# A change to a kernel

A Trainium2 kernel in Tile. Each change is traced through the code before it is run; then its result is given, and at the end why.

## The inputs

From the reference program:

~~~python
kernel_name = 'mk_conv_preact_d1_conv_nchw256_8b64b0'
def setup_inputs(seed: int = 0):
    np.random.seed(seed)
    _w = jnp.asarray
    def _rec_inputs():
        import jax
        import jax.numpy as jnp
        _gk = jax.random.key(seed)
        x = 7.22e-05 + 1 * jax.random.normal(jax.random.fold_in(_gk, 1), (32, 256, 32, 32), jnp.float32)
        return x
    x = _rec_inputs()
    def _L0_conv_setup():
        import jax, jax.numpy as jnp
        import numpy as np
        N_HEADS = 8
        EMBED_C = 256
        OUT_C = 256
        MASK_CENTER = True
        def _to_multihead(t):
            B, C, S = t.shape
            return jnp.transpose(t.reshape(B, N_HEADS, C // N_HEADS, S), (0, 1, 3, 2))
        key = jax.random.key(seed)
        ks = jax.random.split(key, 5)
        B, C, H, W = (32, 256, 32, 32)
        x = jax.random.normal(ks[0], (B, C, H, W), dtype=jnp.float32)
        s = 1.0 / np.sqrt(C)
        q_w = jax.random.normal(ks[1], (EMBED_C, C), dtype=jnp.float32) * s
        q_b = jax.random.normal(ks[2], (EMBED_C,), dtype=jnp.float32) * s
        kv_w = jax.random.normal(ks[3], (EMBED_C + OUT_C, C), dtype=jnp.float32) * s
        kv_b = jax.random.normal(ks[4], (EMBED_C + OUT_C,), dtype=jnp.float32) * s
        return {'x': x, 'q_w': q_w, 'q_b': q_b, 'kv_w': kv_w, 'kv_b': kv_b}
    _L0_conv_all = _L0_conv_setup()
    _L0_conv_in = {k: v for k, v in _L0_conv_all.items() if k in ('q_w', 'q_b', 'kv_w', 'kv_b', )}
    del _L0_conv_all
    return {
        "x": x,
        "L0_conv_q_w": _L0_conv_in["q_w"],
        "L0_conv_q_b": _L0_conv_in["q_b"],
        "L0_conv_kv_w": _L0_conv_in["kv_w"],
        "L0_conv_kv_b": _L0_conv_in["kv_b"],
    }
~~~

## The kernel

This version passes the check below. Parts that the changes do not touch are left out, as marked.

~~~python
import math
from contextlib import ExitStack
import concourse.bass as bass
import concourse.tile as tile
from concourse import mybir
from concourse.masks import make_identity
from concourse._compat import with_exitstack
F32 = mybir.dt.float32
I32 = mybir.dt.int32
AF = mybir.ActivationFunctionType
ALU = mybir.AluOpType
AX = mybir.AxisListType
ENG = mybir.EngineType
PSUM = bass.MemoryType.PSUM
P = 128
HD = 32
CPG = 8
HALF = 512
MASKED = -10000.0
LOWEST = -1.0e30
SUM_MIN = 1.0e-20
SUM_MAX = 1.0e20
HALFBANK = HALF // 2
SHORT = 3 * P
ROW = 64
KEYS = 64
# ... lines 27 to 36 left out
):
    nc = tc.nc
    B, C, H, W = x.shape
    S = H * W
    NG = C // P
    NB = S // P
    NH = S // HALF
    BPH = HALF // P
    SCALE = 1.0 / math.sqrt(HD)
    const = ctx.enter_context(tc.tile_pool(name="const", bufs=1))
    x_in = x.rearrange("b (g p) h w -> b p g (h w)", p=P)
    x_out = out.rearrange("b (g p) h w -> b p g (h w)", p=P)
    ident = const.tile([P, P], F32, name="ident")
    make_identity(nc, ident)
    ones = const.tile([P, 1], F32, name="ones")
    nc.gpsimd.memset(ones, 1.0)
    power = const.tile([P, NG], F32, name="power")
    nc.gpsimd.memset(power, -0.5)
    pick = const.tile([P, HD], F32, name="pick")
    nc.gpsimd.memset(pick, 1.0)
    avg = const.tile([P, P // CPG, CPG], F32, name="avg")
# ... lines 58 to 67 left out
    in_range = const.tile([P, ROW], F32, name="in_range")
    nc.gpsimd.memset(in_range, 1.0)
    inv_last = const.tile([P, 4, HALF // HD], F32, name="inv_last")
    place = const.tile([P, 1], mybir.dt.uint32, name="place")
    nc.gpsimd.iota(place, pattern=[[0, 1]], base=0, channel_multiplier=1)
    group_of = const.tile([P, 1], mybir.dt.uint32, name="group_of")
    nc.vector.tensor_scalar(group_of, place, 3, None, ALU.logical_shift_right)
    eps = const.tile([P, 1], F32, name="eps")
    nc.gpsimd.memset(eps, 1e-5)
    wT = const.tile([P, NG, 3 * C], F32, name="wT")
    qk_bias = const.tile([P, 2, NG], F32, name="qk_bias")
    v_bias_col = const.tile([P, NG], F32, name="v_bias_col")
    def unshifted():
        live = {}
        bank_free = [tc.alloc_semaphore(f"bank_free_{k}") for k in range(2)]
        begun = tc.alloc_semaphore("begun")
        xpool = tc.alloc_tile_pool(name="xpool", bufs=4)
        def load_part(b, g, cols):
            if (g, cols.start) == (0, 0):
                live["x", b] = xpool.tile([P, NG, S], F32, tag="x", name=f"x_{b}")
            nc.sync.dma_start(out=live["x", b][:, g, cols], in_=x_in[b, :, g, cols])
        def load(b):
            width = S if b else HALF
            for g in range(NG):
                for at in range(0, S, width):
                    load_part(b, g, slice(at, at + width))
        load(0)
        work = tc.alloc_tile_pool(name="work", bufs=2)
        qkpool = tc.alloc_tile_pool(name="qkpool", bufs=2)
        epool = tc.alloc_tile_pool(name="epool", bufs=3)
        small = tc.alloc_tile_pool(name="small", bufs=2)
        dram = tc.alloc_tile_pool(name="dram", bufs=2, space=bass.MemoryType.DRAM)
        ps_s = tc.alloc_tile_pool(name="ps_s", bufs=2, space=PSUM)
        ps_t = tc.alloc_tile_pool(name="ps_t", bufs=1, space=PSUM)
        ps_o = tc.alloc_tile_pool(name="ps_o", bufs=1, space=PSUM)
        pools = [xpool, work, qkpool, epool, small, dram, ps_s, ps_t, ps_o]
        def lone(name):
            return ps_o.tile([P, HALF], F32, tag="acc", name=name)
        def room(name):
            at = live.pop("room", None)
            if at is None:
                at = ps_s.tile([P, 2, HALF], F32, tag="sT", name=name)
                live["room"] = at
                return at[:, 0, :]
            return at[:, 1, :]
        def load_weights(junk):
            arrived = live["arrived"] = tc.alloc_semaphore("arrived")
            nc.scalar.activation(junk, live["x", 0][:, 0, HALF : HALF + 1], AF.Identity)
            nc.scalar.sem_inc(arrived, 1)
            nc.sync.wait_ge(arrived, 1)
            for n, w in enumerate((q_w, kv_w[0:C], kv_w[C : 2 * C])):
                live["wn", n] = epool.tile([P, 4, SHORT], F32, tag=f"eh{n}", bufs=1, name=f"wn_{n}")[:, :NG, :C]
                nc.sync.dma_start(out=live["wn", n], in_=w.rearrange("(o p) c -> p o c", p=P))
            nc.sync.dma_start(out=qk_bias[:, 0, :], in_=q_b.rearrange("(g p) -> p g", p=P))
            nc.sync.dma_start(out=qk_bias[:, 1, :], in_=kv_b[0:C].rearrange("(g p) -> p g", p=P))
            nc.sync.dma_start(out=v_bias_col, in_=kv_b[C : 2 * C].rearrange("(g p) -> p g", p=P))
        def turn_weights(n):
            wn = live["wn", n]
            pt = ps_s.tile([P, 2, HALF], F32, tag="sT", name=f"wt_{n}")
            for cc in range(NG):
                for o in range(NG):
                    nc.tensor.transpose(pt[:, cc, o * P : (o + 1) * P], wn[:, o, cc * P : (cc + 1) * P], ident)
            nc.scalar.copy(wT[:, :, n * C : (n + 1) * C], pt[:, :, :C])
        def keep_busy(n, width=P):
            pt = ps_s.tile([P, 2, HALF], F32, tag="sT", name="busy")
            for _ in range(n):
                nc.tensor.matmul(pt[:width, 0, :width], lhsT=ident[:, :width], rhs=ident[:, :width], start=True, stop=True)
        def product(out, lhsT, rhs, start=True, stop=True, more=1):
            for c in range(P // HD):
                part, n = slice(HD * c, HD * (c + 1)), more if c == 0 else 1
                width = rhs.shape[-1] // n
                for k in range(n):
                    cols = slice(k * width, (k + 1) * width)
                    nc.tensor.matmul(
                        out[part, cols], lhsT=lhsT[:, part], rhs=rhs[:, cols], start=start, stop=stop, skip_group_check=True
                    )
        def blocks(tokens, s, turned=False):
            of = tokens.rearrange("p (n t) -> p n t", t=P)[:, s::2, :]
            return of[:, :, ::-1] if turned else of
        def norm_channels(b, g):
            if g == 0:
                live["mv", b] = small.tile([P, NG, 2], F32, tag="mv", name=f"mv_{b}")
                live["st", b] = small.tile([P, NG, NH * 6], F32, tag="st", bufs=1, name=f"st_{b}")
            st = live["st", b][:, g, :].rearrange("p (c s) -> p c s", c=NH)
            for c in range(NH):
                nc.vector.bn_stats(st[:, c, :], live["x", b][:, g, c * HALF : (c + 1) * HALF])
            if b == 0:
                nc.vector.bn_aggr(live["mv", b][:, g, :], st)
        def norm_gather(b):
            n = NH * 6
            each = live["each", b] = dram.tile([P, NG * n], F32, tag="st", name=f"each_{b}")
            nc.sync.dma_start(out=each, in_=live.pop(("st", b)).rearrange("p g s -> p (g s)"))
        def norm_spread(b):
            n = NH * 6
            eight = small.tile([P, HALF], F32, tag="turned", bufs=1, name=f"eight_{b}")[:, : CPG * NG * n]
            live["eight", b] = eight.rearrange("p (c g s) -> p c g s", c=CPG, g=NG)
            nc.gpsimd.indirect_dma_start(
                eight, None, live["each", b].rearrange("(m c) s -> m (c s)", c=CPG),
                bass.IndirectOffsetOnAxis(ap=group_of[:, 0:1], axis=0),
            )
        def norm_groups(b):
            for g in range(NG):
                nc.vector.bn_aggr(live["mv", b][:, g, :], live["eight", b][:, :, g, :])
            mv = live["mv", b]
            live["minus_mean", b] = small.tile([P, NG], F32, tag="mean", name=f"mean_{b}")
            nc.vector.tensor_scalar(live["minus_mean", b], mv[:, :, 0], -1.0, None, ALU.mult)
            live["rstd", b] = small.tile([P, NG], F32, tag="rstd", name=f"rstd_{b}")
            nc.vector.tensor_scalar(live["rstd", b], mv[:, :, 1], 1e-5, None, ALU.add)
        def norm_mean(b):
            mv = live["mv", b]
            pm = lone(f"pm_{b}")
            product(pm[:, :NG], avg, mv[:, :, 0])
            live["dev", b] = small.tile([P, NG], F32, tag="dev", bufs=1, name=f"dev_{b}")
            nc.vector.tensor_sub(live["dev", b], mv[:, :, 0], pm[:, :NG])
            mean = small.tile([P, NG], F32, tag="mean", name=f"mean_{b}")
            nc.scalar.activation(mean, pm[:, :NG], AF.Identity, scale=-1.0)
            live["minus_mean", b] = mean
        def norm_deviation(b):
            mv, dev = live["mv", b], live["dev", b]
            nc.vector.tensor_mul(dev, dev, dev)
            nc.vector.tensor_add(dev, dev, mv[:, :, 1])
        def norm_variance(b):
            pv = lone(f"pv_{b}")
            product(pv[:, :NG], avg, live.pop(("dev", b)))
            rstd = small.tile([P, NG], F32, tag="rstd", name=f"rstd_{b}")
            live["rstd", b] = rstd
            nc.vector.tensor_scalar_add(rstd, pv[:, :NG], 1e-5)
        def norm_rstd(b):
            rstd = live["rstd", b]
            nc.gpsimd.tensor_tensor(rstd, rstd, power, ALU.pow)
            if b == 0:
                return
            live["shift", b] = small.tile([P, NG], F32, tag="shift", name=f"shift_{b}")
            nc.gpsimd.tensor_tensor(live["shift", b], live["minus_mean", b], rstd, ALU.mult)
        def norm_apply(b, hf, g, which=(0, 1)):
            if (g, which[0]) == (0, 0):
                live["xn", b, hf] = work.tile([P, NG, HALF], F32, tag="xn", bufs=2, name=f"xn_{b}_{hf}")
            xn, xt = live["xn", b, hf][:, g, :], live["x", b][:, g, hf * HALF : (hf + 1) * HALF]
            rstd = live["rstd", b][:, g : g + 1]
            for s in which:
                to, of = blocks(xn, s), blocks(xt, s, s == 1)
                if (b, hf, s) == (0, 0, 1):
                    nc.scalar.activation(to, live["less_mean"][:, g], AF.Identity, scale=rstd)
                elif b == 0:
                    nc.vector.tensor_scalar(to, of, live["minus_mean", b][:, g : g + 1], rstd, ALU.add, ALU.mult)
                else:
                    nc.scalar.activation(to, of, AF.Identity, bias=live["shift", b][:, g : g + 1], scale=rstd)
        def project_qk(b, g, n, hf, bank=room):
            key = ("qk"[n], b, g)
            if hf == 0:
                live[key] = qkpool.tile([P, S], F32, tag="qk"[n], name=f"{'qk'[n]}_{b}_{g}")
# ... lines 219 to 228 left out
        def project_v(b, n, bank=room):
            if n == 0:
                live["v", b] = work.tile([P, NB, C], F32, tag="v", name=f"v_{b}")
            pp = bank(f"ppv_{b}_{n}").rearrange("p (s c) -> p s c", c=C)
            hf, at = divmod(2 * n * P, HALF)
            for s in range(2):
                tokens = slice(at + s * P, at + (s + 1) * P)
                for cc in range(NG):
                    product(
                        pp[:, s, :], live["xn", b, hf][:, cc, tokens], wT[:, cc, 2 * C : 3 * C], start=cc == 0, stop=cc == NG - 1,
                    )
            nc.scalar.copy(live["v", b][:, 2 * n : 2 * n + 2, :], pp)
        def projections(b):
            def qk(n, g, hf, *bank):
                return lambda: project_qk(b, g, n, hf, *bank)
            def v(n, *bank):
                return lambda: project_v(b, n, *bank)
            early = [lone] if b == 0 else []
            return [
                qk(0, 0, 0, *early), qk(1, 0, 0), qk(0, 0, 1, *early), v(0, *early), qk(1, 0, 1), qk(0, 1, 0, lone),
                qk(1, 1, 0), v(1), v(2), v(3), qk(0, 1, 1), qk(1, 1, 1, lone),
            ]
        def both(label, kb, first, width, at=0):
            return [(label, c, at, kb, first, width) for c in (0, KEYS)]
        def row(kb, blocks, more=()):
            return [
                ("o", 0, 0, kb + 1, (kb + 1) * P, KEYS), ("o", KEYS, 0, kb + 1, (kb + 1) * P, P),
                ("e", 0, KEYS, kb, kb * P, blocks * P),
                ("e", KEYS, P, kb, kb * P + KEYS, blocks * P - KEYS),
            ] + list(more)
# ... lines 259 to 272 left out
        def program(i):
            named = pieces(i)
            order, waits = [], 0
            for word in VISITS[i][4].split():
                if word == "W":
                    order.append(waits)
                    waits += 1
                else:
# ... lines 281 to 299 left out
            return order, ends, begin
        def score(b, g, to, op):
            j, c, _, at, kb, first, width = op
            rows = slice(HD * j, HD * (j + 1))
            return nc.tensor.matmul(
                to[c : c + KEYS, at : at + width], lhsT=live["k", b, g][rows, kb * P + c : kb * P + c + KEYS],
                rhs=live["q", b, g][rows, first : first + width], start=True, stop=True, skip_group_check=True,
            )
        def select(to, of, odd):
            nc.gpsimd.affine_select(
                out=to, in_=of, pattern=[[0, 4], [(1, -1)[odd], P]], compare_op=ALU.is_gt, fill=0.0, base=0,
                channel_multiplier=(-1, 1)[odd],
            )
        def mask(b, g, i):
            e, eh = live["e", b, g, "L", i], live["e", b, g, "H", i]
            if i == 0:
                select(e[:, :, :P], e[:, :, :P], 0)
                nc.gpsimd.memset(e[0:1, :, 0:1], 1.0)
                select(eh[:, :, :P], eh[:, :, :P], 1)
            elif i < 4:
                square = epool.tile([P, 4, 2 * P], F32, tag="d", bufs=3, name=f"diagonal_{b}_{g}_{i}")
                live["e", b, g, "D", i] = square
                for s in range(2):
                    select(square[:, :, s * P : (s + 1) * P], eh[:, :, (1 - s) * KEYS : (3 - s) * KEYS], s)
        def scores(b, v):
# ... lines 325 to 329 left out
            e = epool.tile([P, 4, HALF], F32, tag="e0" if i < 2 else "e", bufs=4 if i < 2 else 3, name=f"e_{name}")
            eh = epool.tile([P, 4, SHORT], F32, tag=f"eh{(b * N + v) % 3}", bufs=1, name=f"eh_{name}")
            heads = [sooner, [j for j in range(4) if j not in sooner]]
            banks = [ps_s.tile([P, 2, HALF], F32, tag="sT", name=f"sT_{name}_{a}") for a in range(2)]
            tri = ps_t.tile([P, 3 * HALF], F32, tag="tri", name=f"tri_{name}")
# ... lines 335 to 370 left out
        def tile_of(b, g, at):
            kind, i, cols = at
            return live["e", b, g, kind, i][:, :, cols]
        def values(b, v, part):
            g, i = divmod(v, len(VISITS))
            hf, *parts = PRODUCTS[i]
            total = sum(map(len, parts))
            for n, (at, kb, of) in enumerate(parts[part], part * len(parts[0])):
                first, last = FIRST[hf] == i and n == 0, LAST[hf] == i and n == total - 1
                if first:
                    live["acc"] = lone(f"acc_{b}_{g}_{hf}")
                acc, e = live["acc"], tile_of(b, g, at)
                for j in range(4):
                    h = 4 * g + j
                    nc.tensor.matmul(
                        acc[HD * j : HD * (j + 1), of], lhsT=live["v", b][:, kb, h * HD : (h + 1) * HD],
                        rhs=e[:, j, :], start=first, stop=last, skip_group_check=True,
                    )
            if part and LAST[hf] == i:
                if (b, g, hf) == (B - 1, NG - 1, NH - 1):
                    live["num", b, NH * g + hf] = acc
                else:
                    num = work.tile([P, HALF], F32, tag="num", bufs=8, name=f"num_{b}_{g}_{hf}")
                    nc.scalar.copy(num, acc)
                    live["num", b, NH * g + hf] = num
        def add_keys(b, v):
            g, i = divmod(v, len(VISITS))
            for to, at in ADDS[i]:
                to = tile_of(b, g, to)
                nc.vector.tensor_add(to, to, tile_of(b, g, at))
            hf = PRODUCTS[i][0]
            if LAST[hf] == i:
                live["sum", b, g, hf] = live["e", b, g, "L", hf]
        def fold(b, n, rows):
            total = live["sum", b, *divmod(n, NH)]
            if (n, rows) == (1, HD):
                nc.gpsimd.drain()
            if (n, rows) == (1, 2 * HD):
                nc.gpsimd.wait_ge(begun, b + 1)
            nc.gpsimd.dma_start(out=total[:rows], in_=total[rows : 2 * rows], accum_op=ALU.add)
        def stack(b, n):
            if n == 0:
                live["folded", b] = work.tile([P, 4, HALF], F32, tag="folded", bufs=1, name=f"folded_{b}")
            total = live.pop(("sum", b, *divmod(n, NH)))
            nc.sync.dma_start(out=live["folded", b][n * HD : (n + 1) * HD], in_=total[:HD])
        def sum_folded(b, heads):
            if heads.start == 0:
                live["rows", b] = small.tile([P, ROW], F32, tag="rows", name=f"rows_{b}")
            for j in heads:
                turned = small.tile([P, HALF], F32, tag="turned", bufs=1, name=f"turned_{b}_{j}")
                nc.vector.transpose(turned, live["folded", b][:, j, :])
                nc.vector.tensor_reduce(
                    live["rows", b][:, j * HALF // HD : (j + 1) * HALF // HD],
                    turned.rearrange("p (k r) -> p k r", r=HD), AX.X, ALU.add,
                )
        def sum_keys(pd, e, of, start=True, stop=True):
            for j in range(4):
                nc.tensor.matmul(
                    pd[HD * j : HD * (j + 1), of], lhsT=pick, rhs=e[:, j, :],
                    start=start, stop=stop, skip_group_check=True,
                )
        def sums(n, parts, more=True):
            start = ("pd", n) not in live
            if start:
                live["pd", n] = room(f"pd_{n}")
            for k, (at, of) in enumerate(parts):
                sum_keys(
                    live["pd", n], tile_of(B - 1, n // NH, at), of, start and k == 0, k == len(parts) - 1 and not more
                )
            if n == 3:
                live["den", n] = live["pd", n]
            elif not more:
                live["den", n] = small.tile([P, HALF], F32, tag="den", bufs=2, name=f"den_{n}")
                nc.scalar.copy(live["den", n], live["pd", n])
        def check(rows, least, most):
            nc.vector.scalar_tensor_tensor(in_range, rows, least, in_range, ALU.is_ge, ALU.mult)
            nc.vector.scalar_tensor_tensor(in_range, rows, most, in_range, ALU.is_le, ALU.mult)
        def invert(b):
            rows = live["rows", b]
            if b == B - 2:
                check(rows, SUM_MIN, SUM_MAX)
            inv = small.tile([P, ROW], F32, tag="inv", name=f"inv_{b}")
            nc.vector.reciprocal(inv, rows)
            turned = small.tile([P, ROW], F32, tag="inv_turned", name=f"inv_turned_{b}")
            nc.vector.transpose(turned, inv)
            if "inverses" not in live:
                live["inverses"] = dram.tile([B - 1, 2, 4, 2, HALF], F32, tag="inv", bufs=1, name="inverses")
            spread = live["spread", b] = live["inverses"][b]
            nc.sync.dma_start(
                out=spread.rearrange("a n j (m c) -> (n j m) a c", c=HD), in_=turned.rearrange("p (a c) -> p a c", a=2),
            )
        def gather_inverses():
            n = (B - 2) * ROW
            live["gathered"] = xpool.tile([P, NG, S], F32, tag="x", name="gathered").rearrange("p g s -> p (g s)")[:, :n]
            nc.sync.dma_start(
                out=live["gathered"],
                in_=live["inverses"][: B - 2].rearrange("b a n j q -> (b a n j q)").rearrange("(p c) -> p c", p=P),
            )
        def check_gathered():
            inv = live["gathered"]
            held = xpool.tile([P, NG, S], F32, tag="x", name="held").rearrange("p g s -> p (g s)")[:, : (B - 2) * ROW]
            nc.vector.tensor_scalar(held, inv, 1.0 / SUM_MAX, None, ALU.is_ge)
            nc.vector.scalar_tensor_tensor(held, inv, 1.0 / SUM_MIN, held, ALU.is_le, ALU.mult)
            nc.vector.tensor_reduce(in_range, held.rearrange("p (b k) -> p k b", k=ROW), AX.X, ALU.min)
        def with_scores(ahead=0):
            v = live["visit"]
            more = [n for i in range(v + 1, v + 1 + ahead) for n in PROGRAMS[i % len(VISITS)][1].values()]
            nc.sync.wait_ge(bank_free[0], live["free", 0] + more.count(0))
        def spread_inverses(b, h):
            if h == 0:
                live["rb", b] = work.tile([P, 4, HALF], F32, tag="rb", bufs=1, name=f"rb_{b}")
            nc.sync.dma_start(
                out=live["rb", b][h * HD : (h + 1) * HD],
                in_=live["spread", b][h // 2, :, h % 2, :].unsqueeze(0).broadcast_to([HD, 4, HALF]),
            )
        def invert_here(b, n, within=slice(0, HALF)):
            if ("rb", b) not in live:
                live["rb", b] = work.tile([P, 4, HALF], F32, tag="folded", bufs=1, name="rb_last")
            k = (within.stop - within.start) // HD
            turned = small.tile([P, HALF], F32, tag="turned", bufs=1, name=f"turned_{b}_{n}_{within.start}")[:, : k * HD]
            nc.vector.transpose(turned, live["den", n][:, within])
            inv = inv_last[:, n, within.start // HD : within.stop // HD]
            nc.vector.reciprocal(inv, turned.rearrange("p (k r) -> p k r", r=HD)[:, :, 0])
            nc.vector.transpose(
                live["rb", b][:, n, within].rearrange("p (k r) -> p k r", r=HD),
                inv.unsqueeze(2).broadcast_to([P, k, HD]),
            )
        def finish(b, n, within=slice(0, HALF), later=None, queue=nc.sync):
            g, hf = divmod(n, NH)
            cols = slice(hf * HALF + within.start, hf * HALF + within.stop)
            num, rb, xt = live["num", b, n], live["rb", b][:, n, within], live["x", b]
            num = num[:, within]
            nc.vector.tensor_mul(num, num, rb)
            start, count = within.start // P, (within.stop - within.start) // P
            for s in range(min(count, 2)):
                nc.vector.scalar_tensor_tensor(
                    blocks(rb, s), blocks(num, s, (start + s) % 2 == 1), v_bias_col[:, g : g + 1],
                    blocks(xt[:, g, cols], s), ALU.add, ALU.add,
                )
            if cols.start == 0:
                nc.vector.tensor_copy(rb[:, 0:1], xt[:, g, 0:1])
            send = lambda: queue.dma_start(out=x_out[b, :, g, cols], in_=rb)
            if later is None:
                send()
            else:
                later(send)
        def end_last(b):
            both = [slice(0, HALF - P), slice(HALF - P, HALF)]
            for part in both:
                invert_here(b, 3, part)
            last = inv_last.rearrange("p n k -> p (n k)")
            bounds = [small.tile([P, ROW], F32, tag=tag, name=f"{tag}_last") for tag in ("rows", "inv")]
            nc.gpsimd.tensor_scalar(bounds[0], last, 1.0 / SUM_MAX, None, ALU.is_ge)
            nc.gpsimd.tensor_scalar(bounds[1], last, 1.0 / SUM_MIN, None, ALU.is_le)
            pc = room("pc")
            for n, part in enumerate([in_range] + bounds):
                nc.tensor.matmul(pc[0:1, :ROW], lhsT=ones, rhs=part, start=n == 0, stop=n == 2)
            count = const.tile([1, 1], F32, name="count")
            nc.scalar.activation(pc[0:1, :ROW], pc[0:1, :ROW], AF.Identity, accum_out=count)
            inside = const.tile([1, 1], I32, name="inside")
            nc.scalar.copy(inside, count)
            for part in both:
                finish(b, 3, part, queue=nc.sync if part.start == 0 else nc.scalar)
            return inside
        Q = lambda a, b: slice(int(a * P), int(b * P))
        WHOLE = "1s0 2s1 3s2 0L 2L 1L 3L W 0s0 1s1 W 2s2"
        VISITS = [
# ... lines 538 to 549 left out
        N = NG * len(VISITS)
        PROGRAMS = [program(i) for i in range(len(VISITS))]
        PRODUCTS = [
# ... lines 553 to 570 left out
        FIRST, LAST = (0, 2), (1, 4)
        ADDS = [
# ... lines 573 to 578 left out
            [
                (("L", 1, Q(3, 4)), ("H", 3, Q(1.5, 2.5))), (("L", 1, Q(3.5, 4)), ("H", 3, Q(2.5, 3))),
                (("L", 1, Q(0, 4)), ("L", 3, Q(0, 4))), (("L", 1, Q(0, 2)), ("D", 2, Q(0, 2))),
# ... lines 582 to 587 left out
        WHOLE_OF = [(("L", n % NH, Q(0, 4)), Q(0, 4)) for n in range(NG * NH)]
        FIRST_ROWS = [(("H", 0, Q(0, 3)), Q(1, 4)), (("D", 1, Q(0, 2)), Q(2, 4)), (("H", 1, Q(1.5, 2.5)), Q(3, 4))]
        SECOND = [(("L", 2, Q(0, 4)), Q(0, 4)), (("H", 2, Q(1.5, 3)), Q(2, 3.5))]
        THIRD = [
# ... lines 592 to 594 left out
        FOURTH = [(("D", 3, Q(0, 2)), Q(2, 4)), (("L", 4, Q(0, 4)), Q(0, 4)), (("H", 4, Q(0, 3)), Q(1, 4))]
        at, after = {}, {}
        def when(i, f, where=at):
            where.setdefault(i, []).append(f)
        def prepare(b, whens):
            for n, f in zip(whens, [
                lambda: norm_channels(b, 0), lambda: norm_channels(b, 1), lambda: norm_gather(b), lambda: norm_spread(b),
                lambda: norm_groups(b), lambda: norm_rstd(b),
            ] + [lambda hf=hf, g=g: norm_apply(b, hf, g) for hf, g in ((0, 0), (0, 1), (1, 0))]
              + [lambda s=s: norm_apply(b, 1, 1, (s,)) for s in range(2)]):
                if n is None:
                    f()
                elif isinstance(n, tuple):
                    n[1].setdefault(n[0], []).insert(0, f)
                else:
                    when(n, f, after)
        PROJECT = (-5, -4, -2, -3, 0, 1, 1, -1, 2, 4, 3, 6)
        PREPARE = (-12, -11, -10, -10, -9, -8, -7, -6, -4, -4, -3)
        SUMS = (4, 6, 8, 11)
        STACK = (6, 9, 11, 14)
        LOAD = 5
        SPREAD = (1, 1, 3, 4)
        FINISH = (N + 11, N + 11, N + 12, N + 13)
        every = range(4)
        ALIGN = 52, 0, 16
        with tc.manual_schedule(engines={ENG.PE, ENG.Activation, ENG.DVE, ENG.Pool, ENG.SP}):
            junk = small.tile([P, 1], F32, tag="most", name="junk")
# ... lines 622 to 628 left out
            for g in range(NG):
                norm_channels(0, g)
            norm_mean(0)
            keep_busy(6, HD)
            odd = work.tile([P, 4, HALF], F32, tag="folded", bufs=1, name="less_mean")[:, 0, :]
            live["less_mean"] = odd.rearrange("p (g n t) -> p g n t", g=NG, t=P)
            for g in range(NG):
                nc.scalar.activation(
                    live["less_mean"][:, g], blocks(live["x", 0][:, g, :HALF], 1, True), AF.Identity,
                    bias=live["minus_mean", 0][:, g : g + 1],
                )
            if B > 1:
                nc.scalar.sem_inc(live["arrived"], 1)
                nc.sync.wait_ge(live["arrived"], 2)
                load(1)
            for _ in range(ALIGN[2]):
                nc.sync.drain()
            norm_deviation(0)
            norm_variance(0)
            turn_weights(0)
            norm_rstd(0)
            for hf in range(NH):
                for g in range(NG):
                    norm_apply(0, hf, g)
# ... lines 653 to 657 left out
            units = projections(0)
            for n, f in zip((None, None, 0, None, 0, 1, 1, 1) + PROJECT[8:], units):
                if n is None:
                    f()
                else:
                    when(n, f)
            if B > 1:
                prepare(1, (None, None, None, None, 1, 2, 3, 4, 6, 6, 7))
            for b in range(B):
                first, last = b * N, b == B - 1
                if b >= 1:
                    for n, f in zip(PROJECT, projections(b)):
                        when(first + n, f)
                if b >= 2:
                    for n in range(NG * NH):
                        cols = slice(n % NH * HALF, (n % NH + 1) * HALF)
                        v = max(first - 2 * N + LOAD, 0)
                        if n % NH == 0:
                            when(v, lambda n=n: with_scores(n // NH))
                        when(v, lambda b=b, n=n, cols=cols: load_part(b, n // NH, cols))
                    prepare(b, [
                        (first + n, {1: after, 5: at}[k]) if k in (1, 5) else first + n for k, n in enumerate(PREPARE)
                    ])
                if not last:
                    for n in every:
                        v = first + SUMS[n]
                        when(v, lambda b=b, n=n: fold(b, n, 2 * HD), at if n == 0 else after)
                        when(v + 1, lambda b=b, n=n: fold(b, n, HD), after)
                        when(first + STACK[n], lambda b=b, n=n: stack(b, n), at if n else after)
                    late = b == B - 2
                    v = first + N + (4 if late else 5)
                    when(v, lambda b=b: sum_folded(b, every[:2]), after)
                    when(v + 1, lambda b=b: sum_folded(b, every[2:]), after)
                    when(v + 2, lambda b=b: invert(b))
                    for n in every:
                        at_visit = v + 2 + (0 if late else SPREAD[n])
                        if not late and n > 1:
                            when(at_visit, with_scores)
                        when(at_visit, lambda b=b, n=n: spread_inverses(b, n))
                    for n in every:
                        v = first + (N + 8 + n // 2 if late else FINISH[n])
                        later = None if late else lambda send, first=first, v=v, n=n: when(*((first + 2 * N + 3, send) if n < 2 else (v + 1, send, after)))
                        when(v, lambda b=b, n=n, later=later: finish(b, n, later=later), after)
                else:
                    if B > 2:
                        when(first + 4, gather_inverses)
                        when(first + 5, check_gathered, after)
                    when(first + 4, lambda: sums(0, WHOLE_OF[:1], False), after)
                    when(first + 5, lambda: sums(1, WHOLE_OF[1:2] + THIRD + FOURTH, False), after)
                    when(first + 7, lambda: sums(2, WHOLE_OF[2:3] + FIRST_ROWS, False), after)
                    for n, v in enumerate((6, 7, 8)):
                        when(first + v, lambda b=b, n=n: invert_here(b, n), after)
                        when(first + v, lambda b=b, n=n: finish(b, n), after)
            for i in range(B * N + 1):
                live["visit"] = i
                live.pop("room", None)
                if i < B * N:
                    scores(*divmod(i, N))
# ... lines 716 to 718 left out
                if i:
                    values(b, v, 0)
                for f in at.pop(i, ()):
                    f()
                if i:
                    values(b, v, 1)
                    if b < B - 1 or v < 3:
                        add_keys(b, v)
                if i == B * N - 1:
                    sums(3, WHOLE_OF[3:] + SECOND + THIRD)
                for f in after.pop(i, ()):
                    f()
            assert not at and not after
# ... lines 732 to 734 left out
        for ins in nc.cur_bb.bb.instructions:
            if "TilePoolBoundary op=release" in ins.concise():
                tc.declare_no_dep(ins, group="first", reason="exponentials behind them are waited for")
        return inside
    def shifted():
        with ExitStack() as inner:
            pool = inner.enter_context(tc.tile_pool(name="g_pool", bufs=1))
            ps = inner.enter_context(tc.tile_pool(name="g_ps", bufs=1, space=PSUM))
            v_bias = pool.tile([P, C], F32, name="v_bias")
            nc.sync.dma_start(out=v_bias, in_=kv_b[C : 2 * C].rearrange("(o c) -> o c", o=1).broadcast_to([P, C]))
            masked_bias = pool.tile([P, 1], F32, name="masked_bias")
            nc.gpsimd.memset(masked_bias, MASKED)
            hidden_i = pool.tile([P, NB], I32, name="hidden_i")
            nc.gpsimd.iota(hidden_i, pattern=[[-P, NB]], base=S, channel_multiplier=-1)
            hidden = pool.tile([P, NB], F32, name="hidden")
            nc.gpsimd.tensor_copy(hidden, hidden_i)
            mask = pool.tile([P, 2 * S], F32, name="mask")
# ... lines 752 to 756 left out
            head_rows = pool.tile([P, 4], F32, name="head_rows")
# ... lines 758 to 766 left out
            head_cols = pool.tile([P, 4 * P], F32, name="head_cols")
# ... lines 768 to 770 left out
            with tc.For_i(0, B, 1) as b:
                xt = pool.tile([P, NG, S], F32, name="g_x")
                nc.sync.dma_start(out=xt, in_=x_in[bass.ds(b, 1)].rearrange("o p g s -> p (o g) s"))
                mv = pool.tile([P, NG, 2], F32, name="g_mv")
                for g in range(NG):
                    st = pool.tile([P, NH, 6], F32, name="g_st")
# ... lines 777 to 779 left out
                pp = ps.tile([P, HALF], F32, name="g_pp")
                nc.tensor.matmul(pp[:, :NG], lhsT=avg, rhs=mv[:, :, 0], start=True, stop=True)
                mean = pool.tile([P, NG], F32, name="g_mean")
                nc.scalar.activation(mean, pp[:, :NG], AF.Identity, scale=-1.0)
                dev = pool.tile([P, NG], F32, name="g_dev")
# ... lines 785 to 788 left out
                rstd = pool.tile([P, NG], F32, name="g_rstd")
                nc.scalar.activation(rstd, pp[:, :NG], AF.Identity, bias=eps)
                nc.gpsimd.tensor_tensor(rstd, rstd, power, ALU.pow)
                xn = pool.tile([P, NG, S], F32, name="g_xn")
# ... lines 793 to 796 left out
                v = pool.tile([P, NB * C], F32, name="g_v")
                still = pool.tile([P, NG, P], F32, name="g_still")
# ... lines 799 to 805 left out
                y = pool.tile([P, NG * S], F32, name="g_y")
                nc.gpsimd.tensor_copy(y, xt.rearrange("p g s -> p (g s)"))
                with tc.For_i(0, NG, 1) as g:
                    qk = pool.tile([P, 2 * S], F32, name="g_qk")
# ... lines 810 to 821 left out
                    vg = pool.tile([P, NB, P], F32, name="g_vg")
                    nc.gpsimd.tensor_copy(vg, v.rearrange("p (k c) -> p k c", c=C)[:, :, bass.ds(g * P, P)])
                    with tc.For_i(0, NB, 1) as i, tc.For_i(0, 4, 1) as j:
                        qj = pool.tile([P, P], F32, name="g_qj")
                        nc.scalar.activation(qj, qk[:, bass.ds(i * P, P)], AF.Identity, scale=head_rows[:, bass.ds(j, 1)])
                        sc = ps.tile([P, S], F32, name="g_sc")
# ... lines 828 to 832 left out
                        e = pool.tile([P, S], F32, name="g_e")
                        nc.vector.tensor_add(e, sc, mask[:, bass.ds(S - i * P, S)])
                        shift = pool.tile([P, 1], F32, name="g_shift")
                        nc.vector.tensor_reduce(shift, e, AX.X, ALU.max)
                        nc.vector.tensor_scalar(shift, shift, -1.0, -MASKED, ALU.mult, ALU.min)
                        rest = pool.tile([P, 1], F32, name="g_rest")
                        nc.scalar.activation(rest, shift, AF.Exp, bias=masked_bias)
                        nc.gpsimd.tensor_tensor(rest, rest, hidden[:, bass.ds(i, 1)], ALU.mult)
                        total = pool.tile([P, 1], F32, name="g_total")
# ... lines 842 to 845 left out
                        vj = pool.tile([P, NB, P], F32, name="g_vj")
# ... lines 847 to 849 left out
                        pt = ps.tile([P, S], F32, name="g_pt")
                        for k in range(NB):
                            nc.tensor.transpose(pt[:, k * P : (k + 1) * P], e[:, k * P : (k + 1) * P], ident)
                        eT = pool.tile([P, S], F32, name="g_eT")
                        nc.scalar.copy(eT, pt)
                        acc = ps.tile([P, P], F32, name="g_acc")
# ... lines 856 to 865 left out
    ALL = 3 * P * ROW
# ... lines 867 to 871 left out
_INS = ["x", "L0_conv_q_w", "L0_conv_q_b", "L0_conv_kv_w", "L0_conv_kv_b"]
def kernel(**inputs):
# ... lines 874 to 880 left out
    for name in _INS:
        a = _np.ascontiguousarray(inputs[name])
        arrays[f"in_{name}_dram"] = a
        args.append(nc.dram_tensor(f"in_{name}_dram", a.shape, _mybir.dt.from_np(a.dtype), kind="ExternalInput").ap())
    shape = inputs["x"].shape
    args.append(nc.dram_tensor("out_0_dram", shape, _mybir.dt.float32, kind="ExternalOutput").ap())
# ... lines 887 to 891 left out
~~~

## The check

Each version is built for the chip and then run in the instruction-level simulator with its race detector on. The run must end, and the outputs must be finite and agree with the reference within bounds. A version can fail by a data race, a semaphore race, a deadlock, NaN or inf, wrong values, a read of memory that it has not written, or a refusal by the build. The simulator fills memory that was never written with NaN and refuses most reads of bytes that still belong to an earlier tile. Tile gives a tile its slot at its first write; tiles of one tag take their slots in the order in which the code first writes them, while other ready work may be reordered; a deadlock over slots is found when the kernel is built.

## Change 1, to the kernel above

~~~diff
--- before.py
+++ after.py
@@ -149,30 +149,32 @@
                 live["mv", b] = small.tile([P, NG, 2], F32, tag="mv", name=f"mv_{b}")
                 live["st", b] = small.tile([P, NG, NH * 6], F32, tag="st", bufs=1, name=f"st_{b}")
             st = live["st", b][:, g, :].rearrange("p (c s) -> p c s", c=NH)
-            for c in range(NH):
+            def one(c):
                 nc.vector.bn_stats(st[:, c, :], live["x", b][:, g, c * HALF : (c + 1) * HALF])
+            steps = [lambda c=c: one(c) for c in range(NH)]
             if b == 0:
-                nc.vector.bn_aggr(live["mv", b][:, g, :], st)
+                steps.append(lambda: nc.vector.bn_aggr(live["mv", b][:, g, :], st))
+            return steps
         def norm_gather(b):
             n = NH * 6
             each = live["each", b] = dram.tile([P, NG * n], F32, tag="st", name=f"each_{b}")
             nc.sync.dma_start(out=each, in_=live.pop(("st", b)).rearrange("p g s -> p (g s)"))
         def norm_spread(b):
             n = NH * 6
-            eight = small.tile([P, HALF], F32, tag="turned", bufs=1, name=f"eight_{b}")[:, : CPG * NG * n]
+            eight = small.tile([P, HALF], F32, tag="turned", name=f"eight_{b}")[:, : CPG * NG * n]
             live["eight", b] = eight.rearrange("p (c g s) -> p c g s", c=CPG, g=NG)
             nc.gpsimd.indirect_dma_start(
                 eight, None, live["each", b].rearrange("(m c) s -> m (c s)", c=CPG),
                 bass.IndirectOffsetOnAxis(ap=group_of[:, 0:1], axis=0),
             )
         def norm_groups(b):
-            for g in range(NG):
-                nc.vector.bn_aggr(live["mv", b][:, g, :], live["eight", b][:, :, g, :])
             mv = live["mv", b]
-            live["minus_mean", b] = small.tile([P, NG], F32, tag="mean", name=f"mean_{b}")
-            nc.vector.tensor_scalar(live["minus_mean", b], mv[:, :, 0], -1.0, None, ALU.mult)
-            live["rstd", b] = small.tile([P, NG], F32, tag="rstd", name=f"rstd_{b}")
-            nc.vector.tensor_scalar(live["rstd", b], mv[:, :, 1], 1e-5, None, ALU.add)
+            mean = live["minus_mean", b] = small.tile([P, NG], F32, tag="mean", name=f"mean_{b}")
+            rstd = live["rstd", b] = small.tile([P, NG], F32, tag="rstd", name=f"rstd_{b}")
+            return [lambda g=g: nc.vector.bn_aggr(mv[:, g, :], live["eight", b][:, :, g, :]) for g in range(NG)] + [
+                lambda: nc.vector.tensor_scalar(mean, mv[:, :, 0], -1.0, None, ALU.mult),
+                lambda: nc.vector.tensor_scalar(rstd, mv[:, :, 1], 1e-5, None, ALU.add),
+            ]
         def norm_mean(b):
             mv = live["mv", b]
             pm = lone(f"pm_{b}")
@@ -395,12 +397,19 @@
                     live["num", b, NH * g + hf] = num
         def add_keys(b, v):
             g, i = divmod(v, len(VISITS))
-            for to, at in ADDS[i]:
+            def one(to, at):
                 to = tile_of(b, g, to)
                 nc.vector.tensor_add(to, to, tile_of(b, g, at))
             hf = PRODUCTS[i][0]
             if LAST[hf] == i:
                 live["sum", b, g, hf] = live["e", b, g, "L", hf]
+            return [lambda pair=pair: one(*pair) for pair in ADDS[i]]
+        def in_turn(chains):
+            chains = [list(c) for c in chains]
+            while any(chains):
+                for c in chains:
+                    if c:
+                        c.pop(0)()
         def fold(b, n, rows):
             total = live["sum", b, *divmod(n, NH)]
             if (n, rows) == (1, HD):
@@ -416,13 +425,15 @@
         def sum_folded(b, heads):
             if heads.start == 0:
                 live["rows", b] = small.tile([P, ROW], F32, tag="rows", name=f"rows_{b}")
-            for j in heads:
-                turned = small.tile([P, HALF], F32, tag="turned", bufs=1, name=f"turned_{b}_{j}")
-                nc.vector.transpose(turned, live["folded", b][:, j, :])
+            def turn(j):
+                live["turned", j] = small.tile([P, HALF], F32, tag="turned", name=f"turned_{b}_{j}")
+                nc.vector.transpose(live["turned", j], live["folded", b][:, j, :])
+            def reduce(j):
                 nc.vector.tensor_reduce(
                     live["rows", b][:, j * HALF // HD : (j + 1) * HALF // HD],
-                    turned.rearrange("p (k r) -> p k r", r=HD), AX.X, ALU.add,
+                    live.pop(("turned", j)).rearrange("p (k r) -> p k r", r=HD), AX.X, ALU.add,
                 )
+            return [lambda j=j, f=f: f(j) for f in (turn, reduce) for j in heads]
         def sum_keys(pd, e, of, start=True, stop=True):
             for j in range(4):
                 nc.tensor.matmul(
@@ -445,12 +456,13 @@
         def check(rows, least, most):
             nc.vector.scalar_tensor_tensor(in_range, rows, least, in_range, ALU.is_ge, ALU.mult)
             nc.vector.scalar_tensor_tensor(in_range, rows, most, in_range, ALU.is_le, ALU.mult)
-        def invert(b):
+        def invert(b, between=lambda: None):
             rows = live["rows", b]
             if b == B - 2:
                 check(rows, SUM_MIN, SUM_MAX)
             inv = small.tile([P, ROW], F32, tag="inv", name=f"inv_{b}")
             nc.vector.reciprocal(inv, rows)
+            between()
             turned = small.tile([P, ROW], F32, tag="inv_turned", name=f"inv_turned_{b}")
             nc.vector.transpose(turned, inv)
             if "inverses" not in live:
@@ -487,7 +499,7 @@
             if ("rb", b) not in live:
                 live["rb", b] = work.tile([P, 4, HALF], F32, tag="folded", bufs=1, name="rb_last")
             k = (within.stop - within.start) // HD
-            turned = small.tile([P, HALF], F32, tag="turned", bufs=1, name=f"turned_{b}_{n}_{within.start}")[:, : k * HD]
+            turned = small.tile([P, HALF], F32, tag="turned", name=f"turned_{b}_{n}_{within.start}")[:, : k * HD]
             nc.vector.transpose(turned, live["den", n][:, within])
             inv = inv_last[:, n, within.start // HD : within.stop // HD]
             nc.vector.reciprocal(inv, turned.rearrange("p (k r) -> p k r", r=HD)[:, :, 0])
@@ -500,20 +512,24 @@
             cols = slice(hf * HALF + within.start, hf * HALF + within.stop)
             num, rb, xt = live["num", b, n], live["rb", b][:, n, within], live["x", b]
             num = num[:, within]
-            nc.vector.tensor_mul(num, num, rb)
             start, count = within.start // P, (within.stop - within.start) // P
-            for s in range(min(count, 2)):
+            def add(s):
                 nc.vector.scalar_tensor_tensor(
                     blocks(rb, s), blocks(num, s, (start + s) % 2 == 1), v_bias_col[:, g : g + 1],
                     blocks(xt[:, g, cols], s), ALU.add, ALU.add,
                 )
-            if cols.start == 0:
-                nc.vector.tensor_copy(rb[:, 0:1], xt[:, g, 0:1])
-            send = lambda: queue.dma_start(out=x_out[b, :, g, cols], in_=rb)
-            if later is None:
-                send()
-            else:
-                later(send)
+            def end():
+                if cols.start == 0:
+                    nc.vector.tensor_copy(rb[:, 0:1], xt[:, g, 0:1])
+                send = lambda: queue.dma_start(out=x_out[b, :, g, cols], in_=rb)
+                if later is None:
+                    send()
+                else:
+                    later(send)
+            parts = min(count, 2)
+            return [lambda: nc.vector.tensor_mul(num, num, rb)] + [lambda s=s: add(s) for s in range(parts - 1)] + [
+                lambda: (add(parts - 1), end())
+            ]
         def end_last(b):
             both = [slice(0, HALF - P), slice(HALF - P, HALF)]
             for part in both:
@@ -530,7 +546,7 @@
             inside = const.tile([1, 1], I32, name="inside")
             nc.scalar.copy(inside, count)
             for part in both:
-                finish(b, 3, part, queue=nc.sync if part.start == 0 else nc.scalar)
+                in_turn([finish(b, 3, part, queue=nc.sync if part.start == 0 else nc.scalar)])
             return inside
         Q = lambda a, b: slice(int(a * P), int(b * P))
         WHOLE = "1s0 2s1 3s2 0L 2L 1L 3L W 0s0 1s1 W 2s2"
@@ -577,8 +593,8 @@
             ],
             [(("L", 1, Q(2, 3.5)), ("H", 2, Q(1.5, 3))), (("L", 1, Q(0, 4)), ("L", 2, Q(0, 4)))],
             [
-                (("L", 1, Q(3, 4)), ("H", 3, Q(1.5, 2.5))), (("L", 1, Q(3.5, 4)), ("H", 3, Q(2.5, 3))),
-                (("L", 1, Q(0, 4)), ("L", 3, Q(0, 4))), (("L", 1, Q(0, 2)), ("D", 2, Q(0, 2))),
+                (("L", 1, Q(3, 4)), ("H", 3, Q(1.5, 2.5))), (("L", 1, Q(0, 2)), ("D", 2, Q(0, 2))),
+                (("L", 1, Q(3.5, 4)), ("H", 3, Q(2.5, 3))), (("L", 1, Q(0, 4)), ("L", 3, Q(0, 4))),
             ],
             [
                 (("L", 1, Q(1, 4)), ("H", 4, Q(0, 3))), (("L", 1, Q(0, 4)), ("L", 4, Q(0, 4))),
@@ -593,7 +609,7 @@
             (("H", 3, Q(1.5, 2.5)), Q(3, 4)), (("H", 3, Q(2.5, 3)), Q(3.5, 4)),
         ]
         FOURTH = [(("D", 3, Q(0, 2)), Q(2, 4)), (("L", 4, Q(0, 4)), Q(0, 4)), (("H", 4, Q(0, 3)), Q(1, 4))]
-        at, after = {}, {}
+        at, after, beside = {}, {}, {}
         def when(i, f, where=at):
             where.setdefault(i, []).append(f)
         def prepare(b, whens):
@@ -603,18 +619,23 @@
             ] + [lambda hf=hf, g=g: norm_apply(b, hf, g) for hf, g in ((0, 0), (0, 1), (1, 0))]
               + [lambda s=s: norm_apply(b, 1, 1, (s,)) for s in range(2)]):
                 if n is None:
-                    f()
+                    in_turn([f() or []])
                 elif isinstance(n, tuple):
                     n[1].setdefault(n[0], []).insert(0, f)
                 else:
                     when(n, f, after)
+        def between():
+            for chain in live["chains"]:
+                if chain:
+                    chain.pop(0)()
+                    return
         PROJECT = (-5, -4, -2, -3, 0, 1, 1, -1, 2, 4, 3, 6)
-        PREPARE = (-12, -11, -10, -10, -9, -8, -7, -6, -4, -4, -3)
+        PREPARE = (-13, -12, -10, -10, -9, -8, -7, -6, -4, -4, -3)
         SUMS = (4, 6, 8, 11)
         STACK = (6, 9, 11, 14)
         LOAD = 5
         SPREAD = (1, 1, 3, 4)
-        FINISH = (N + 11, N + 11, N + 12, N + 13)
+        FINISH = (N + 10, N + 11, N + 12, N + 13)
         every = range(4)
         ALIGN = 52, 0, 16
         with tc.manual_schedule(engines={ENG.PE, ENG.Activation, ENG.DVE, ENG.Pool, ENG.SP}):
@@ -627,7 +648,7 @@
                 nc.gpsimd.wait_ge(live["arrived"], 1)
             keep_busy(56, HD)
             for g in range(NG):
-                norm_channels(0, g)
+                in_turn([norm_channels(0, g)])
             norm_mean(0)
             keep_busy(6, HD)
             odd = work.tile([P, 4, HALF], F32, tag="folded", bufs=1, name="less_mean")[:, 0, :]
@@ -662,7 +683,7 @@
                 else:
                     when(n, f)
             if B > 1:
-                prepare(1, (None, None, None, None, 1, 2, 3, 4, 6, 6, 7))
+                prepare(1, (None, None, None, None, (1, beside), 2, 3, 4, 6, 6, 7))
             for b in range(B):
                 first, last = b * N, b == B - 1
                 if b >= 1:
@@ -676,7 +697,7 @@
                             when(v, lambda n=n: with_scores(n // NH))
                         when(v, lambda b=b, n=n, cols=cols: load_part(b, n // NH, cols))
                     prepare(b, [
-                        (first + n, {1: after, 5: at}[k]) if k in (1, 5) else first + n for k, n in enumerate(PREPARE)
+                        (first + n, {5: at}.get(k, beside)) if k in (0, 1, 4, 5) else first + n for k, n in enumerate(PREPARE)
                     ])
                 if not last:
                     for n in every:
@@ -686,9 +707,9 @@
                         when(first + STACK[n], lambda b=b, n=n: stack(b, n), at if n else after)
                     late = b == B - 2
                     v = first + N + (4 if late else 5)
-                    when(v, lambda b=b: sum_folded(b, every[:2]), after)
-                    when(v + 1, lambda b=b: sum_folded(b, every[2:]), after)
-                    when(v + 2, lambda b=b: invert(b))
+                    when(v, lambda b=b: sum_folded(b, every[:2]), beside)
+                    when(v + 1, lambda b=b: sum_folded(b, every[2:]), beside)
+                    when(v + 2, lambda b=b: invert(b, between))
                     for n in every:
                         at_visit = v + 2 + (0 if late else SPREAD[n])
                         if not late and n > 1:
@@ -697,7 +718,7 @@
                     for n in every:
                         v = first + (N + 8 + n // 2 if late else FINISH[n])
                         later = None if late else lambda send, first=first, v=v, n=n: when(*((first + 2 * N + 3, send) if n < 2 else (v + 1, send, after)))
-                        when(v, lambda b=b, n=n, later=later: finish(b, n, later=later), after)
+                        when(v, lambda b=b, n=n, later=later: finish(b, n, later=later), beside)
                 else:
                     if B > 2:
                         when(first + 4, gather_inverses)
@@ -707,7 +728,7 @@
                     when(first + 7, lambda: sums(2, WHOLE_OF[2:3] + FIRST_ROWS, False), after)
                     for n, v in enumerate((6, 7, 8)):
                         when(first + v, lambda b=b, n=n: invert_here(b, n), after)
-                        when(first + v, lambda b=b, n=n: finish(b, n), after)
+                        when(first + v, lambda b=b, n=n: in_turn([finish(b, n)]), after)
             for i in range(B * N + 1):
                 live["visit"] = i
                 live.pop("room", None)
@@ -716,19 +737,20 @@
                 b, v = divmod(i - 1, N)
                 if i == B * N:
                     sums(3, FOURTH, False)
+                live["chains"] = [f() for f in beside.pop(i, ())]
                 if i:
                     values(b, v, 0)
                 for f in at.pop(i, ()):
                     f()
                 if i:
                     values(b, v, 1)
-                    if b < B - 1 or v < 3:
-                        add_keys(b, v)
+                    adds = [add_keys(b, v)] if b < B - 1 or v < 3 else []
+                    in_turn(adds + live["chains"])
                 if i == B * N - 1:
                     sums(3, WHOLE_OF[3:] + SECOND + THIRD)
                 for f in after.pop(i, ()):
                     f()
-            assert not at and not after
+            assert not at and not after and not beside
             inside = end_last(B - 1)
         for p in reversed(pools):
             p.release()
~~~

### Trace

1. Hunks in order.
 - `norm_channels` returns a list of steps; same `st`, `mv`.
 - `norm_spread`: `eight` drops `bufs=1` (tag `turned`, pool default 2).
 - `norm_groups` creates `mean` and `rstd` at the call and returns four DVE steps.
 - `add_keys` returns steps; `in_turn` is new and deals one step per chain.
 - `sum_folded` returns turn, turn, reduce, reduce over two `turned` slots.
 - `invert` gains `between()`. `invert_here` drops `bufs=1`.
 - `finish` returns mul, add, (add, end). `end_last` drains it with `in_turn`.
 - `ADDS[3]`: four entries reordered.
 - `beside` and `between` are new. `PREPARE[0:2]` goes from -12, -11 to -13, -12. `FINISH[0]` goes from N+11 to N+10.
 - Norm, fold-sum and finish work moves to `beside`. The main loop builds `live["chains"]` after the scores and drains it after `values(b, v, 1)`.

2. Numbers. `LAST = (1, 4)` and `divmod(v, len(VISITS))` with `PRODUCTS[i]` for i up to 4 give five visits per group, so N = 2 * 5 = 10. B = 32, NH = 2. Image b has first = 10b.

3. Order inside a visit: scores, chain construction, `values(...,0)`, the `at` list, `values(...,1)`, `in_turn(adds + chains)`, then `after`. A `beside` step that is not popped by `between` is therefore emitted after all of that visit's `at` work and before its `after` work.

4. Norm statistics. For b = 2, `norm_channels` runs at visits 7 and 8, and the load is put at max(20 - 20 + 5, 0) = 5. For b = 4 the load is at 25 and the statistics at 27 and 28; the slot of x_0 is last read by `finish(0, 3)` at 23. The gather is at 10b - 10, after the statistics at 10b - 13 and 10b - 12. `norm_gather` at 10(b-1) - 10 precedes the next `st` tile at 10b - 13, so the single `st` slot is free.

5. `norm_groups` at 10b - 9 in `beside`: `live["eight", b]` is written by `norm_spread` at 10b - 10 in `after`, one visit earlier. For image 1 the spread is emitted in `prepare` and the groups at visit 1. `in_turn([f() or []])` copes with `norm_gather` returning None. This chain is ordered.

6. Tag `turned` with two slots. Visits modulo 10: `eight` is written at 0 and read at 1; `sum_folded` turns at 5 and 6 (4 and 5 for image 30); `invert_here` comes at 6, 7, 8 of the last image. Turns j = 0 and 1 hold both slots, reduces follow, and only then do turns 2 and 3 start in the next visit. No turn needs a slot whose reader is emitted behind it on DVE.

7. Space, since one more 2048 B slot is added. Per partition: x 32768; work 8192 + 16384 + 16384 + 8192 + 8192 = 57344; q and k 16384; epool 32768 + 24576 + 18432 + 12288 = 88064; printed const tiles padded to 32 B 8096; small, with `turned` at 4096 and `den` at 4096, 10176. The sum is 212832, against 224 KiB less the 16 KiB descriptor scratch, 212992, which the Trainium skill gives on its SBUF page as about 208 KiB. The margin is thin. Lines 58 to 67 are left out and may hold a small const tile, so this stays a minor open risk.

8. `ADDS[3]`: the four additions all accumulate into ("L", 1) in place, sources H3, D2, H3, L3. Reordering alters only fp32 rounding. `live["sum", ...]` is set at the call and read by `fold` in a later list. Fine.

9. `between` in `invert` at residue 7: `live["chains"]` holds `norm_channels(b', 0)`, whose first `bn_stats` is popped, and the remainder is drained later. Where there is no chain the function falls through. `rows` was reduced at residue 6.

10. Now the moved finish. For b = 0: `v = first + N + 5` = 15, and `at_visit = v + 2 + SPREAD[n]` gives 18, 18, 20, 21 for `spread_inverses(b, n)`. `FINISH = (N + 10, ...)` puts `finish(0, 0)` at 20, then 21, 22, 23. Does the finish for n need only the spread numbered n?

11. The two indices are different things. `spread_inverses(b, h)` writes `live["rb", b][h * HD : (h + 1) * HD]`: 32 partitions, all four blocks of the middle axis, as `broadcast_to([HD, 4, HALF])` confirms. `finish` takes `rb = live["rb", b][:, n, within]`: one block, all 128 partitions. Each finish therefore reads what all four spreads write.

12. Trace of `rb_0`. Visit 18: h = 0 and 1 fill partitions 0-63. Visit 20, `at`: h = 2 fills 64-95. Visit 20, `in_turn`: `nc.vector.tensor_mul(num, num, rb)` reads `rb[:, 0, :]` on partitions 0-127. Visit 21, `at`: h = 3 fills 96-127. At the multiply, partitions 96-127 of `rb_0` have no writer emitted yet.

13. Can another line fill them or delay the read? The tag `rb` has `bufs=1` in `work`, used only by `spread_inverses`; the tile `rb_last` uses tag `folded`. `rb_0` is the first tile in that slot, so nothing wrote those bytes before. Dependencies come from earlier accesses in program order, and the DMA of h = 3 comes later, so it waits on the read rather than the reverse. Chains are drained in the same visit, so visit 20 cannot slip to 21.

14. The earlier value N + 11 = 21, in `after`, came behind the `at` spread of visit 21. At 21 the new `finish(0, 1)` also runs after `at`, so n = 1, 2, 3 see all four spreads. Only n = 0 is early. In image 30 (`late`) the spreads are at first + 16 and the finishes at first + 18 and 19, in order.

15. A second effect: the h = 3 DMA at 21 would also overwrite block 0 of partitions 96-127 after the finish wrote its result there and before the `send` at first + 23. The bad read comes first.

16. Weighing: the read in step 12 holds for every image b up to 29 on any schedule, and meets never-written SBUF at b = 0. It ranks above the thin space margin of step 7, which is only possible. Were the read let through, NaN would follow from the filled memory, but the unwritten read is met earlier. The forecast is a failure by reading memory that was never written.

Verdict before the run: it reads memory that it has not written, or goes out of bounds (chance of passing: 4 in 100).

### Result

The version read memory that it had not written, or went out of bounds.

~~~text
RuntimeError: Attempt to read data for sbuf tensor rb_0_1940 (id: 132) accessed memory that's partially uninitialized
~~~

## Trying a fix

Steps 10 to 14 found it: the message's `rb_0` is the tile of `spread_inverses`, half-read at visit 20. A repair must emit all four spreads before `finish(0, 0)`; advancing the fourth to visit 20's `at` list keeps the new `FINISH`. The other finishes already follow all four.

~~~diff
--- before.py
+++ after.py
@@ -635,5 +635,5 @@
         STACK = (6, 9, 11, 14)
         LOAD = 5
-        SPREAD = (1, 1, 3, 4)
+        SPREAD = (1, 1, 3, 3)
         FINISH = (N + 10, N + 11, N + 12, N + 13)
         every = range(4)
~~~

For images 0 to 29 the last spread is now emitted in visit `first + 20`, before the drained finish, so block 0 is whole when multiplied and no later spread overwrites the result. Space and tile count stay the same. `with_scores` repeats its wait at 20 and drops the one at 21; a fault in that wait is the small remaining risk, along with one hidden behind the first. Passing is likely. Chance of passing: 86 in 100.

The patched version passed the check.

The run confirms that with `SPREAD = (1, 1, 3, 3)` no unwritten read is left, and that the repeated wait at visit 20 is harmless in this check; no chip ran it. The patch cures the fault and keeps `FINISH`. It gives up the fourth spread's place one visit after the third. "half-read at visit 20" is false: the multiply reads block 0 whole, on 128 partitions of which 96 were written.

## Why change 1 failed

The rule that decides the case is that the data dependencies within one tile put an access only behind earlier accesses to that tile in emission; the printed order of the code and the message bear it out. Before the change, the finish of block 0 stood in `after` of the visit whose `at` list held the last spread, and this protected it.

By the code, a chip would give wrong values: on partitions 96 to 127 the multiply takes bytes that nothing wrote for image 0 and bytes of the previous image's `rb` tile for images 1 to 29, and the late spread then overwrites the finished rows of block 0 there before the send at first + 23.

The trace in hindsight. The forecast was right. Step 11 decided it, by separating the partition index `h` of the spread from the block index `n` of the finish; steps 12 and 13 then compared the visits and found no other writer.

The recount agrees: 212832 bytes, a thin margin, image 30 at first + 16 and first + 18. N = 10 was inferred, as `VISITS` is partly left out, but N cancels between spread and finish.

The runs settle step 7's doubt: the failing version was built and simulated, and the patched version has the same second `turned` slot. The overwrite of step 15 shares the cause and is gone in the patched version, where the finish follows the last spread within visit first + 20.

To carry over. When a change moves a consumer earlier or a producer later, list every producer of the tile that the consumer reads and compare the axis each producer slices with the axis the consumer slices; matching loop counts (here `h` and `n`, both 0 to 3) do not mean that one producer feeds one consumer.
